# A change to a kernel

A Trainium2 kernel in raw Bass. Each change is traced through the code before it is run; then its result is given, and at the end why.

## The inputs

From the reference program:

~~~python
kernel_name = 'mk_adaln_attn_ffn_d1_seqx_r8_677b2c'
~~~

The reference program's inputs, by name, type and shape:

~~~text
x: float32 [32, 32, 512]
itok_B_0_7: int32 [32]
itok_B_2182_4065: int32 [32]
itok_Bx16_0_63: int32 [32, 16]
itok_B_207_1644: int32 [32]
_lenS: int32 [32]
L0_cond_W_sess: float32 [8, 32, 64]
L0_cond_b_sess: float32 [8, 64]
L0_cond_W2: float32 [64, 32]
L0_cond_b2: float32 [32]
L0_attn_w_down: float32 [128, 512]
L0_attn_b_down: float32 [128]
L0_attn_w_up: float32 [512, 128]
L0_attn_b_up: float32 [512]
L0_attn_gate1: float32 []
L0_attn_hy_in_w: float32 [552, 128]
L0_attn_hy_conv_w: float32 [288, 1, 7]
L0_attn_hy_conv_b: float32 [288]
L0_attn_hy_dt_bias: float32 [4]
L0_attn_hy_A_log: float32 [4]
L0_attn_hy_D: float32 [4]
L0_attn_hy_fcD_w: float32 [4, 256]
L0_attn_hy_norm_w: float32 [256]
L0_attn_hy_out_w: float32 [128, 256]
L0_cond2_Wq: float32 [4096, 512]
L0_cond2_Wk: float32 [1024, 512]
L0_cond2_Wv: float32 [1024, 512]
L0_cond2_Wo: float32 [512, 4096]
L0_cond2_q_norm_w: float32 [128]
L0_cond2_k_norm_w: float32 [128]
L0_cond2_k_cache: float32 [64, 32, 8, 128]
L0_cond2_v_cache: float32 [64, 32, 8, 128]
L0_ffn_Wq: float32 [64, 512]
L0_ffn_Wr: float32 [48, 64]
L0_ffn_aux_keys: float32 [128, 64]
L0_ffn_aux_values: float32 [128, 512]
L0_ffn_Wvd: float32 [32, 512]
L0_ffn_Wvu: float32 [512, 32]
L0_ffn_Wu1: float32 [128, 512]
L0_ffn_bu1: float32 [128]
L0_ffn_Wu2: float32 [1, 128]
L0_ffn_bu2: float32 [1]
L0_ffn_gate_w1: float32 []
L0_ffn_gate_bias: float32 []
L0_ffn_log_rel: float32 [128]
~~~

## The kernel

This version passes the check below. Parts that the changes do not touch are left out, as marked.

~~~python
from contextlib import ExitStack
import numpy as np
import concourse.bass as bass
from concourse import mybir
F32 = mybir.dt.float32
F16 = mybir.dt.float16
I32 = mybir.dt.int32
ACT = mybir.ActivationFunctionType
ALU = mybir.AluOpType
AXX = mybir.AxisListType.X
ds = bass.ds
P = 128
B, S, HID = 32, 32, 512
TOK = B * S
HALF = TOK // 2
KC = HID // P
SESS, CHID = 8, 64
DM, DIN, DST, NH, DCONV = 128, 256, 16, 4, 7
PADL = S + DCONV - 1
D, HQ, HK = 128, 32, 8
REP = HQ // HK
PAGES, NPP = 64, 16
LC = NPP * S
LK = LC + S
BOT, RDIM, NSLOT, TOPK, VB = 64, 48, 128, 8, 32
SCALE = 1.0 / float(np.sqrt(D))
THETA = 10000.0
TILES = TOK // P
BPT = P // S
PACK_A = [
# ... lines 31 to 37 left out
PACK_B = [
    ("ident", P), ("iota", LC),
]
PACK_C = [
# ... lines 42 to 45 left out
def columns(pack):
    at, out = 0, {}
    for name, n in pack:
        out[name] = (at, n)
        at += n
    return out, at
COL_A, COLS_A = columns(PACK_A)
COL_B, COLS_B = columns(PACK_B)
COL_C, COLS_C = columns(PACK_C)
PI2_A, PI2_B = 6.28125, 0.0019350051879882812
PI2_C = float(2 * np.pi - PI2_A - PI2_B)
ROUND = 12582912.0
PI = 3.1415925
NEG = -1e30
EPS_HYDRA, EPS_QK = 1e-5, 1e-6
INTS = 4 * B
NPAIR = B // 2
NCHAIN = 44
KTILES, VTILES, QTILES = 16, 16, 16
WCOLS = 512
WTILES = 8
WSCALE = 256.0
QTURNS = 4
WSLOTS = [("wkT", n) for n in range(2)] + [("wvT", n) for n in range(2)] + [("wqT", n) for n in range(HK)]
UNITS = B * HK
def adaln_attention_ffn(nc, t):
    with ExitStack() as ctx:
        def sem(name):
            return ctx.enter_context(nc.semaphore(name))
        def sb(stack, name, shape, dt=F32):
            return stack.enter_context(nc.sbuf_tensor(name, shape, dt))
        psum = ctx.enter_context(nc.psum_tensor("psum", [P, 8, 512], F32))
        def bank(n):
            return psum[:, n, :]
        pkb = sb(ctx, "pkb", [P, COLS_B])
        x2T = sb(ctx, "x2T", [P, KC, TOK])
        ints = sb(ctx, "ints", [P, INTS], I32)
# ... lines 83 to 89 left out
        with ExitStack() as c1:
            wland = sb(c1, "wland", [P, 2, KC, WCOLS])
            w16 = sb(c1, "w16", [P, 2, 2, KC, WCOLS], F16)
            tabs = sb(c1, "tabs", [P, 4, TOK])
            with ExitStack() as s1:
                pka = sb(s1, "pka", [P, COLS_A])
                xmid = sb(s1, "xmid", [P, TOK])
                u = sb(s1, "u", [P, TOK])
                with ExitStack() as st:
                    xc = sb(st, "xc", [2 * S, NPAIR, HID])
                    wgat = sb(st, "wgat", [2 * S, NPAIR, P])
                    wst = sb(st, "wst", [2 * S, 2, P])
                    cmask = sb(st, "cmask", [2 * S, NPAIR])
                    tmask = sb(st, "tmask", [P, KC, B])
                    onehot = sb(st, "onehot", [SESS, B])
                    bias1 = sb(st, "bias1", [P, NPAIR])
                    hbuf = sb(st, "hbuf", [P, 2, HID])
                    condT = sb(st, "condT", [P, KC, TOK])
                    ang = sb(st, "ang", [P, TOK])
                    turns = sb(st, "turns", [P, 2, TOK])
                with ExitStack() as st:
# ... lines 111 to 114 left out
                    Bt = sb(st, "Bt", [DST, TOK])
                    Ct = sb(st, "Ct", [DST, TOK + 2])
                    zs = sb(st, "zs", [P, 2, TOK])
                    xtok = sb(st, "xtok", [P, TILES, DIN])
                    dtv = sb(st, "dtv", [P, 5, TILES * 2 * NH])
                    dtd = sb(st, "dtd", [P, 4, TILES * NH])
                    negA = sb(st, "negA", [P, NH])
                    Rm = sb(st, "Rm", [P, 2, TILES * NH, S])
                    E = sb(st, "E", [P, TILES * NH, S])
                    W12 = sb(st, "W12", [P, 2, TILES, S])
                    M = sb(st, "M", [P, TILES * NH, P])
                    yb = sb(st, "yb", [P, 2, TOK])
                    rb = sb(st, "rb", [P, 2, HALF])
                    outw = sb(st, "outw", [P, 2, DM])
                    alpha = sb(st, "alpha", [P, 3])
            T12 = Rm
            with ExitStack() as st:
                KT = sb(st, "KT", [P, PAGES * HK * S])
                x16 = sb(st, "x16", [P, 2, KC, TOK], F16)
                stage = sb(st, "stage", [P, 4, REP * HALF])
                ab = sb(st, "ab", [P, 3, 2, HALF])
# ... lines 136 to 153 left out
        with ExitStack() as st:
# ... lines 155 to 167 left out
            AV = sb(st, "AV", [NSLOT, VB])
# ... lines 169 to 180 left out
        def A(name, rows=P, lo=0):
            a, n = COL_A[name]
            return pka[lo:lo + rows, a:a + n]
        def G(name, rows=P, lo=0):
            a, n = COL_B[name]
            return pkb[lo:lo + rows, a:a + n]
        def C(name, rows=P, lo=0):
            a, n = COL_C[name]
            return pkc[lo:lo + rows, a:a + n]
        s_pka, s_pkb, s_x, s_ids, s_xT = sem("s_pka"), sem("s_pkb"), sem("s_x"), sem("s_ids"), sem("s_xT")
        s_wz, s_gather = sem("s_wz"), sem("s_gather")
        s_prep, s_bias = sem("s_prep"), sem("s_bias")
        s_masks = sem("s_masks")
        s_wst = sem("s_wst")
        s_h1, s_g1 = sem("s_h1"), sem("s_g1")
        s_co, s_ca, s_cT = sem("s_co"), sem("s_ca"), sem("s_cT")
        s_dn, s_xm = sem("s_dn"), sem("s_xm")
        s_xc = sem("s_xc")
        s_ang, s_sin, s_tab = sem("s_ang"), sem("s_sin"), sem("s_tab")
        s_hz, s_hzs = sem("s_hz"), sem("s_hzs")
# ... lines 201 to 209 left out
        s_al, s_hf, s_up, s_x2 = sem("s_al"), sem("s_hf"), sem("s_up"), sem("s_x2")
        s_w, s_wh, s_wl = [sem("s_w0"), sem("s_w1")], sem("s_wh"), sem("s_wl")
# ... lines 212 to 234 left out
        block = ctx.enter_context(nc.Block())
        def after(eng, sem, value):
            if not isinstance(value, int) or value > 0:
                eng.wait_ge(sem, value)
        def page_number(eng, b, n):
            return eng.value_load(table[0:1, ds(NPP * b + n, 1)], min_val=0, max_val=PAGES - 1)
        def bc(ap, axis, shape):
            return ap.unsqueeze(axis).to_broadcast(shape)
        def score(j):
            return psum[:, 2 * (j % 2):2 * (j % 2) + 2, :].rearrange("p a n -> p (a n)")[:, 0:LK]
        def by_batch(ap):
            return ap.rearrange("p (b s) -> p b s", s=S)
        ko = [stage[:, 2 * h:2 * h + 2, :].rearrange("p a n -> p (a n)").rearrange("p (b g s) -> p b g s", g=HK, s=S)
# ... lines 248 to 250 left out
        ksq = [vo[:, n, :] for n in range(2)]
        diag = [vo[:, 2 + n, :].rearrange("p (a c) -> p a c", c=P) for n in range(2)]
        def landed(par, h):
            return oland[:, par, B // 2 * h:B // 2 * (h + 1)].rearrange("p b (r s) -> p b r s", r=REP)
        def head_major(part, h):
            return part[:, :, HALF * h:HALF * h + HALF].rearrange("p r (b s) -> p b r s", s=S)
        @block.sync
        def _(sp):
            sp.dma_start(ints[:, :], t["ints"]).then_inc(s_ids, 16)
            sp.dma_start(pka[:, :], t["packa"]).then_inc(s_pka, 16)
            xv = t["x"].rearrange("(p j) c w -> (j c) p w", j=2)
            for j in range(2):
                sp.dma_start(xc[S * j:S * j + S, :, :],
                             t["x"].rearrange("(p j) c w -> j c p w", j=2)[j]).then_inc(s_x, 16)
            sp.wait_ge(s_ids, 16)
            sp.wait_ge(s_wz, 1)
            with sp.Fori(0, NPAIR) as p:
                for j in range(2):
                    sid = sp.value_load(ints[0:1, ds(2 * p + j, 1)], min_val=0, max_val=SESS - 1)
                    sp.dma_start(wgat[S * j:S * j + S, ds(p, 1), CHID * j:CHID * j + CHID],
                                 t["wsess"][ds(sid, 1), :, :].rearrange("a c h -> c a h")).then_inc(s_gather, 16)
            sp.dma_start(x2T[:, :, :], t["xT"].rearrange("(k p) n -> p k n", p=P)).then_inc(s_xT, 16)
            sp.dma_start(pkb[:, :], t["packb"]).then_inc(s_pkb, 16)
            sp.dma_start(table[:, :], t["table"]).then_inc(s_ids, 16)
            def load_weights(n):
                if n >= 2:
                    sp.wait_ge(s_wh, n - 1)
                    sp.wait_ge(s_wl, n - 1)
                name, at = WSLOTS[n]
                sp.dma_start(wland[:, n % 2], t[name].rearrange("(k p) n -> p k n", p=P)[:, :, WCOLS * at:WCOLS * at + WCOLS]).then_inc(s_w[n % 2], 16)
            for n in range(3):
                load_weights(n)
# ... lines 283 to 307 left out
            def load_keys(b, par):
                after(sp, s_sc, 8 * b - 8)
                sp.dma_start(qring[:, par, :], t["q_s"][ds(b, 1)].rearrange("a p n -> p (a n)")).then_inc(s_in[par], 16)
                sp.dma_start(kring[:, par, NPP, :], t["k_s"][ds(b, 1)].rearrange("a p n -> p (a n)")).then_inc(s_in[par], 16)
            def load_values(b, par):
                after(sp, s_pv, 8 * b - 8)
                sp.dma_start(vring[0:S, par, BPT, :], t["v_s"][ds(S * b, S), :]).then_inc(s_v[par], 16)
                for n in range(NPP):
                    page = page_number(sp, b, n)
                    sp.dma_start(vring[S * (n % BPT):S * (n % BPT) + S, par, n // BPT, :],
                                 pages[ds(page, 1)].rearrange("a s n -> s (a n)")).then_inc(s_v[par], 16)
            def store(b, par):
                sp.wait_ge(s_ov, 8 * b + 8)
                sp.dma_start(t["o_s"][ds(b, 1)].rearrange("a p n -> p (a n)"), oring[:, par, :]).then_inc(s_ost[par], 16)
# ... lines 322 to 340 left out
            def load_output_weights(g):
                sp.dma_start(wolands[g % 2][:, :, :],
                             t["woT"][REP * D * g:REP * D * (g + 1), :].rearrange("(h p) n -> p h n", p=P)).then_inc(s_wo[g % 2], 16)
            def load_outputs(g, lo, hi, done):
                sp.dma_start(oland[:, g % 2, lo:hi, :], ov[:, lo:hi, P * g:P * g + P]).then_inc(done[g % 2], 16)
# ... lines 346 to 372 left out
        def _(pool):
# ... lines 374 to 389 left out
            pool.memset(Ct[:, TOK + 1:TOK + 2], 0.0).then_inc(s_hz, 1)
            pool.memset(M[:, :, :], 0.0).then_inc(s_hz, 1)
            with pool.Fori(0, 2) as i:
                pool.wait_ge(s_W, 16 * i + 16)
                pool.wait_ge(s_seg, 2 * i + 2)
                w4 = bc(W12[:, 1], 2, [P, TILES, NH, S])
                d4 = bc(dtd[:, 1].rearrange("p (a h) -> p a h", h=NH), 3, [P, TILES, NH, S])
                pool.tensor_tensor(T12[:, 1].rearrange("p (a h) s -> p a h s", h=NH), w4, d4, ALU.mult).then_inc(s_T, 1)
                pool.wait_ge(s_T, 3 * i + 2)
                pool.tensor_tensor(T12[:, 0], T12[:, 0], T12[:, 1], ALU.add).then_inc(s_T, 1)
            pool.wait_ge(s_x2, 2 * KC)
            for n in range(2 * KC):
                h, k = n // KC, n % KC
                sl = slice(HALF * h, HALF * h + HALF)
                pool.wait_ge(s_xh, n + 1)
                pool.tensor_tensor(x16[:, 1, k, sl], x2T[:, k, sl], x16[:, 0, k, sl], ALU.subtract).then_inc(s_xl, 1)
            for n in range(KTILES):
                pool.wait_ge(s_ab, n + 1)
                pool.tensor_tensor(ab[:, n % 3, 0, :], ab[:, n % 3, 0, :], ab[:, n % 3, 1, :], ALU.add).then_inc(s_add, 1)
            with pool.Fori(0, QTURNS) as i:
                for n in range(QTILES):
# ... lines 411 to 414 left out
                    pool.tensor_tensor(qor[m % 2][:, :, r, :], by_batch(ab[:, n % 2, 0, :]),
                                       by_batch(ab[:, n % 2, 1, :]), ALU.add).then_inc(s_po, 1)
            def normalise(n, slot):
                pool.wait_ge(s_rc, n + 1)
                pool.sem_inc(s_seen, 1)
                pool.tensor_scalar(prob[:, slot, :], prob[:, slot, :], ri[:, slot:slot + 1], 1.0,
                                   ALU.mult, ALU.mult).then_inc(s_pn, 1)
            normalise(0, 0)
            normalise(1, 1)
            def pool_turn(i):
                for j in range(16):
                    n = 16 * i + j
                    if not (isinstance(i, int) and n + 2 >= UNITS):
                        normalise(n + 2, (j + 2) % 4)
            pool_turn(0)
            with pool.Fori(1, 15) as i:
                pool_turn(i)
            pool_turn(15)
            pool.wait_ge(s_hT, TILES)
            pool.tensor_tensor(x2T[:, :, :], x2T[:, :, :], hT[:, :, :], ALU.add).then_inc(s_fa, 1)
        @block.scalar
        def _(act):
            with act.Fori(0, 2) as h:
                for p in range(8):
                    n = 8 * h + p
                    if p == 0:
                        act.wait_ge(s_prep, 9)
                    act.wait_ge(s_h1, n + 1)
                    if p >= 2:
                        act.wait_ge(s_co, KC * (n - 1))
                    act.activation(hbuf[:, p % 2, :], bank(p % 2), ACT.Gelu,
                                   bias=bias1[:, ds(n, 1)]).then_inc(s_g1, 1)
                act.wait_ge(s_dn, h + 1)
                act.activation(xmid[:, :].rearrange("p (s b) -> p b s", b=B)[:, ds(16 * h, 16), :],
                               by_batch(bank(6)), ACT.Gelu, bias=A("bdown")).then_inc(s_xm, 1)
            act.wait_ge(s_ang, 2)
            for n in range(2):
                act.activation(turns[:, n, :], turns[:, n, :], ACT.Sin).then_inc(s_sin, 1)
            def split_weights(n, par):
                par %= 2
                act.wait_ge(s_w[par], 8 * n + 16 - 8 * par)
                after(act, s_pj, WTILES * (n - 1))
                act.activation(w16[:, par, 0], wland[:, par], ACT.Copy, scale=WSCALE).then_inc(s_wh, 1)
            split_weights(0, 0)
            act.wait_ge(s_hz, 5)
            act.activation(alpha[:, 0:1], A("gate1"), ACT.Sigmoid).then_inc(s_al, 1)
            act.activation(negA[:, :], A("alog"), ACT.Exp).then_inc(s_al, 1)
            with act.Fori(0, 2) as i:
                for n, (dst, c) in enumerate([(bcpad, None), (xpad, 0), (xpad, 1)]):
                    for h in range(2):
                        act.wait_ge(s_pr, 6 * i + 2 * n + h + 1)
                        src = bank(2 * n + h)[0:3 * DST] if c is None else bank(2 * n + h)
                        out = bcpad[:, 16 * h:16 * h + 16, DCONV - 1:] if c is None else \
                            xpad[:, c, 16 * h:16 * h + 16, DCONV - 1:]
                        act.activation(out, by_batch(src), ACT.Copy).then_inc(s_xp, 1)
                act.wait_ge(s_nv, i + 1)
                act.activation(dtv[:, 2, :], dtv[:, 1, :], ACT.Exp).then_inc(s_ey, 1)
                for n in range(4):
                    act.wait_ge(s_zp, 4 * i + n + 1)
# ... lines 474 to 479 left out
                for h in range(2):
                    act.wait_ge(s_seg, 2 * i + h + 1)
                    act.activation(E[:, 16 * h:16 * h + 16, :], by_batch(bank(h)), ACT.Exp).then_inc(s_E, 1)
                for c in range(2):
                    act.wait_ge(s_cv, 3 * i + c + 2)
# ... lines 485 to 489 left out
                act.wait_ge(s_yz, 4 * i + 4)
                for c in range(2):
                    act.activation(cacc[:, c, :], yb[:, c, :], ACT.Square).then_inc(s_ysq, 1)
                for h in range(2):
                    act.wait_ge(s_rr, 2 * i + h + 1)
                    act.activation(rb[:, h, :], rb[:, h, :], ACT.Sqrt).then_inc(s_rb, 1)
            act.wait_ge(s_x2, 2 * KC)
            for n in range(2 * KC):
                h, k = n // KC, n % KC
                sl = slice(HALF * h, HALF * h + HALF)
                act.activation(x16[:, 0, k, sl], x2T[:, k, sl], ACT.Copy).then_inc(s_xh, 1)
            def key_rms(n):
                act.wait_ge(s_ss, n + 1)
                act.activation(kms[:, n, :], bank(6 + n % 2)[:, 0:4], ACT.Sqrt, bias=eps_qk[:, :]).then_inc(s_kr1, 1)
            for n in range(KTILES):
                act.wait_ge(s_pj, n + 1)
                if n >= 2:
                    act.wait_ge(s_ss, n - 1)
                act.activation(ksq[n % 2], bank(n % 4), ACT.Square, scale=1 / WSCALE).then_inc(s_sq, 1)
                if n % WTILES == 1:
                    split_weights(n // WTILES + 1, n // WTILES + 1)
# ... lines 511 to 515 left out
            for n in range(VTILES):
                act.wait_ge(s_pj, KTILES + n + 1)
                if n >= 4:
                    act.wait_ge(s_vst[n % 4], 16 * (n // 4))
                act.activation(vo[:, n % 4, :], bank(n % 4), ACT.Copy, scale=1 / WSCALE).then_inc(s_ve, 1)
                if n % WTILES == 1:
                    split_weights(3 + n // WTILES, 3 + n // WTILES)
            act.wait_ge(s_kst, 32)
            def act_queries(i):
                for n in range(QTILES):
                    m, r = n // 4, n % 4
                    act.wait_ge(s_pj, KTILES + VTILES + QTILES * i + n + 1)
                    if r == 0:
                        act.wait_ge(s_ss, KTILES + 4 * i + m - 1)
                    act.activation(sqr[m % 2][:, :, r, :], by_batch(bank(n % 4)), ACT.Square, scale=1 / WSCALE).then_inc(s_sq, 1)
                    slot = 4 + 2 * i + n // WTILES
                    if n % WTILES == 1 and not (isinstance(i, int) and slot == len(WSLOTS) - 1):
                        split_weights(slot + 1, n // WTILES + 1)
# ... lines 534 to 538 left out
            def exponentials(n, col, slot):
                act.wait_ge(s_nb, n + 1)
                act.activation(prob[:, slot, :], prob[:, slot, :], ACT.Exp, bias=nb[:, slot:slot + 1],
                               scale=rq[:, col], accum_out=rs[:, slot:slot + 1]).then_inc(s_ex, 1)
# ... lines 543 to 595 left out
            act.wait_ge(s_ler, 1)
            act.activation(sm[:, 1, :], bank(6)[:, 0:TILES], ACT.Sigmoid, bias=C("fbu2")).then_inc(s_sg, 1)
            act.wait_ge(s_ga, 1)
            act.activation(sm[:, 4, :], sm[:, 3, :], ACT.Sigmoid, bias=C("fgb"), scale=C("fgw")).then_inc(s_gb, 1)
            act.wait_ge(s_am, 1)
            for n in range(TILES):
# ... lines 602 to 610 left out
        def _(dve):
            done = [0]
            def prep(ins):
                done[0] += 1
                ins.then_inc(s_prep, 1)
                dve.wait_ge(s_prep, done[0])
            dve.wait_ge(s_ids, 16)
            prep(dve.tensor_copy(intf[:, :], ints[:, :]))
            dve.wait_ge(s_pka, 16)
            dve.tensor_scalar(onehot[:, :], intf[0:SESS, 0:B], A("sessidx", SESS), None, ALU.is_equal).then_inc(s_masks, 1)
            for j in range(2):
                dve.tensor_scalar(cmask[S * j:S * j + S, :], intf[S * j:S * j + S, B + j:2 * B:2],
# ... lines 623 to 627 left out
            dve.wait_ge(s_prep, done[0])
            dve.wait_ge(s_bias, 1)
            for j in range(2):
                dve.tensor_copy(bias1[CHID * j:CHID * j + CHID, :], bank(7)[CHID * j:CHID * j + CHID, j:B:2]).then_inc(s_prep, 1)
            done[0] += 2
            dve.wait_ge(s_prep, done[0])
            dve.wait_ge(s_gather, 16 * B)
            with dve.Fori(0, 2) as h:
                for p in range(8):
                    n = 8 * h + p
                    if p >= 2:
                        dve.wait_ge(s_h1, n - 1)
                    dve.tensor_scalar(wst[:, p % 2, :], wgat[:, ds(n, 1), :].rearrange("p a n -> p (a n)"),
                                      cmask[:, ds(n, 1)], None, ALU.mult).then_inc(s_wst, 1)
                for k in range(KC):
                    dve.wait_ge(s_co, 8 * KC * h + 7 * KC + k + 1)
                    out = condT[:, k, ds(HALF * h, HALF)].rearrange("p (b s) -> p b s", s=S)
                    dve.tensor_tensor(out, by_batch(bank(2 + k)), bc(A("b2"), 1, [P, 16, S]), ALU.add).then_inc(s_ca, 1)
                    dve.wait_ge(s_ca, KC * h + k + 1)
                    dve.tensor_tensor(out, out, bc(tmask[:, k, ds(16 * h, 16)], 2, [P, 16, S]),
                                      ALU.mult).then_inc(s_cT, 1)
            prep(dve.tensor_tensor(by_batch(ang[:, :]), bc(intf[:, 3 * B:4 * B], 2, [P, B, S]),
                                   bc(A("srow"), 1, [P, B, S]), ALU.add))
            prep(dve.tensor_scalar(ang[:, :], ang[:, :], A("invf"), None, ALU.mult))
            for n in range(2):
                tn = turns[:, n, :]
                count = condT[:, n, :]
                if n == 0:
                    dve.wait_ge(s_xc, 2 * KC)
                    dve.wait_ge(s_dn, 2)
                prep(dve.tensor_scalar(count, ang[:, :], float(1 / (2 * np.pi)), 0.25 * n, ALU.mult, ALU.add))
                prep(dve.tensor_scalar(count, count, ROUND, ROUND, ALU.add, ALU.subtract))
                prep(dve.scalar_tensor_tensor(out=tn, in0=count, scalar=-PI2_A, in1=ang[:, :], op0=ALU.mult, op1=ALU.add))
                prep(dve.scalar_tensor_tensor(out=tn, in0=count, scalar=-PI2_B, in1=tn, op0=ALU.mult, op1=ALU.add))
                prep(dve.scalar_tensor_tensor(out=tn, in0=count, scalar=-PI2_C, in1=tn, op0=ALU.mult, op1=ALU.add))
                if n == 1:
                    prep(dve.tensor_scalar(tn, tn, float(np.pi / 2), None, ALU.add))
                dve.tensor_scalar(tn, tn, PI, -PI, ALU.min, ALU.max).then_inc(s_ang, 1)
            for n in range(4):
                sine = n % 2
                dve.wait_ge(s_sin, 2 - sine)
                dve.tensor_scalar(tabs[:, n, :], turns[:, 1 - sine, :], A("qnw") if n < 2 else A("knw"),
                                  A("sign") if sine else 1 / WSCALE, ALU.mult, ALU.mult).then_inc(s_tab, 1)
            def split_weights(n, par):
                par %= 2
                dve.wait_ge(s_wh, n + 1)
                dve.scalar_tensor_tensor(out=w16[:, par, 1], in0=wland[:, par], scalar=WSCALE, in1=w16[:, par, 0],
                                         op0=ALU.mult, op1=ALU.subtract).then_inc(s_wl, 1)
            split_weights(0, 0)
            dve.wait_ge(s_xm, 2)
            dve.wait_ge(s_al, 2)
            prep(dve.tensor_scalar(negA[:, :], negA[:, :], -1.0, None, ALU.mult))
            prep(dve.tensor_scalar(alpha[:, 1:2], alpha[:, 0:1], 1.0, None, ALU.add))
            prep(dve.tensor_scalar(alpha[:, 2:3], alpha[:, 0:1], -1.0, 1.0, ALU.mult, ALU.add))
            for c in range(2):
                prep(dve.tensor_scalar(outw[:, c, :], A("outw")[:, DM * c:DM * c + DM], A("normw")[:, c:c + 1],
                                       None, ALU.mult))
            dve.wait_ge(s_hz, 5)
            dve.tensor_copy(u[:, :], xmid[:, :]).then_inc(s_u, 1)
            ta = "p (a h) -> p a h"
            with dve.Fori(0, 2) as i:
                steps = [0]
                def step(ins):
                    steps[0] += 1
                    ins.then_inc(s_hd, 1)
                    dve.wait_ge(s_hd, NCHAIN * i + steps[0])
# ... lines 694 to 698 left out
                def convolve(src, w, dst):
                    out = dst.rearrange("p (a s) -> p a s", s=S)
                    step(dve.tensor_scalar(out, src[:, :, 0:S], w[:, 0:1], None, ALU.mult))
                    for k in range(1, DCONV):
                        ins = dve.scalar_tensor_tensor(out=out, in0=src[:, :, k:k + S], scalar=w[:, k:k + 1],
                                                       in1=out, op0=ALU.mult, op1=ALU.add)
                        if k < DCONV - 1:
                            step(ins)
                    ins.then_inc(s_cv, 1)
# ... lines 708 to 726 left out
                for d, side in enumerate(("before", "after")):
                    dve.tensor_tensor(Rm[:, d], bc(dtd[:, 2 + d, :], 2, [P, TILES * NH, S]),
                                      bc(A(side), 1, [P, TILES * NH, S]), ALU.mult).then_inc(s_R, 1)
                dve.wait_ge(s_xp, 6 * i + 4)
                convolve(xpad[:, 0], A("convx")[:, 0:DCONV], cacc[:, 0, :])
                for d, side in enumerate(("before", "after")):
                    for m in range(2):
                        dve.wait_ge(s_GG, 4 * i + 2 * d + m + 1)
                        src = bank((6, 4)[d] + m).rearrange("p (a c) -> p a c", a=4)
                        for q in range(BPT):
                            lo = S * q
                            dve.tensor_tensor(W12[lo:lo + S, d, 4 * m:4 * m + 4, :], src[lo:lo + S, :, lo:lo + S],
                                              bc(A(side, S, lo), 1, [S, 4, S]), ALU.mult).then_inc(s_W, 1)
                dve.wait_ge(s_xp, 6 * i + 6)
                convolve(xpad[:, 1], A("convx")[:, DCONV:2 * DCONV], cacc[:, 1, :])
                dve.wait_ge(s_W, 16 * i + 16)
                dve.wait_ge(s_seg, 2 * i + 2)
                dve.tensor_tensor(T12[:, 0].rearrange("p (a h) s -> p a h s", h=NH),
                                  bc(W12[:, 0], 2, [P, TILES, NH, S]),
                                  bc(dtd[:, 0].rearrange(ta, h=NH), 3, [P, TILES, NH, S]), ALU.mult).then_inc(s_T, 1)
                dve.wait_ge(s_T, 3 * i + 3)
                dve.wait_ge(s_E, 2 * i + 2)
                for q in range(BPT):
                    lo = S * q
                    dve.tensor_tensor(M[lo:lo + S, :, lo:lo + S], T12[lo:lo + S, 0], E[lo:lo + S], ALU.mult).then_inc(s_M, 1)
                for n in range(4):
                    c, h = n // 2, n % 2
                    sl = slice(HALF * h, HALF * h + HALF)
                    dve.wait_ge(s_r, 4 * i + n + 1)
# ... lines 756 to 771 left out
                    dve.wait_ge(s_rb, 2 * i + h + 1)
                    ins = dve.tensor_tensor(u[:, sl], bank(6 + h), rb[:, h, :], ALU.mult)
                    if h == 0:
                        step(ins)
                ins.then_inc(s_u, 1)
                assert steps[0] == NCHAIN, steps
            dve.wait_ge(s_u, 3)
            prep(dve.tensor_scalar(u[:, :], u[:, :], alpha[:, 2:3], None, ALU.mult))
            dve.scalar_tensor_tensor(out=u[:, :], in0=xmid[:, :], scalar=alpha[:, 1:2], in1=u[:, :],
                                     op0=ALU.mult, op1=ALU.add).then_inc(s_hf, 1)
            for n in range(2 * KC):
                h, k = n // KC, n % KC
                sl = slice(HALF * h, HALF * h + HALF)
                dve.wait_ge(s_up, n + 1)
                if n == 0:
                    dve.wait_ge(s_xc, 2 * KC)
                dve.scalar_tensor_tensor(out=x2T[:, k, sl], in0=bank(n), scalar=A("bup")[:, k:k + 1],
                                         in1=x2T[:, k, sl], op0=ALU.add, op1=ALU.add).then_inc(s_x2, 1)
            def rotate(tile, slot, h, tab):
                sl = slice(HALF * h, HALF * h + HALF)
                dve.tensor_tensor(ab[:, slot, 0, :], tile, tabs[:, tab, sl], ALU.mult).then_inc(s_ab0, 1)
                dve.tensor_tensor(ab[0:64, slot, 1, :], tile[64:P], tabs[64:P, tab + 1, sl], ALU.mult).then_inc(s_ab0, 1)
                dve.tensor_tensor(ab[64:P, slot, 1, :], tile[0:64], tabs[0:64, tab + 1, sl], ALU.mult).then_inc(s_ab, 1)
            def key_diagonal(n):
                dve.wait_ge(s_kr1, n + 1)
                prep(dve.reciprocal(kms[:, n, :], kms[:, n, :]))
                if n >= 2:
                    dve.wait_ge(s_kb, n - 1)
                dve.tensor_tensor(diag[n % 2], bc(G("ident"), 1, [P, 4, P]), bc(kms[:, n, :], 2, [P, 4, P]),
                                  ALU.mult).then_inc(s_kr2, 1)
            def normalise_key(n):
                h, g = n // 4 % 2, 4 * (n // 8) + n % 4
                dve.wait_ge(s_add, n + 1)
                dve.wait_ge(s_kb, n + 1)
                dve.tensor_tensor(ko[h][:, :, g, :], by_batch(ab[:, n % 3, 0, :]), by_batch(bank(4 + n % 2)),
                                  ALU.mult).then_inc(s_po, 1)
# ... lines 808 to 821 left out
            def copy_page(par, n, page):
                dve.tensor_copy(kring[:, par, n, :], KT[:, ds(page * (HK * S), HK * S)]).then_inc(s_kc, 1)
            def dve_queries(i):
                for n in range(QTILES):
# ... lines 826 to 845 left out
            def cached_mask(b):
                dve.tensor_scalar(mask[:, 0:LC], G("iota"), b, NEG, ALU.is_ge, ALU.mult).then_inc(s_msk, 1)
            def col(tensor, n):
                return tensor[:, n:n + 1] if isinstance(n, int) else tensor[:, ds(n, 1)]
            def masked_max(n, b, j):
                slot = j % 4
                if j % 8 == 0:
                    after(dve, s_mx, n)
                    cached_mask(col(intf, 3 * B + b))
                    dve.wait_ge(s_msk, b + 2)
                dve.wait_ge(s_sc, n + 1)
                after(dve, s_tp, n - 3)
                dve.sem_inc(s_seen, 1)
                dve.tensor_tensor_reduce(out=prob[:, slot, :], in0=score(j), in1=mask[:, :], scale=1.0,
                                         scalar=-3e38, op0=ALU.add, op1=ALU.max,
                                         accum_out=mx[:, slot:slot + 1]).then_inc(s_mx, 1)
            def exponent_bias(n, j):
                slot = j % 4
                dve.wait_ge(s_mx, n + 1)
                dve.tensor_tensor(nb[:, slot:slot + 1], mx[:, slot:slot + 1], col(nrq, n), ALU.mult).then_inc(s_nb, 1)
            def inverse(n, j):
                dve.wait_ge(s_ex, n + 1)
                dve.reciprocal(ri[:, j % 4:j % 4 + 1], rs[:, j % 4:j % 4 + 1]).then_inc(s_rc, 1)
# ... lines 869 to 981 left out
            def encoder_out(n, p):
                pe.wait_ge(s_g1, n + 1)
                for k in range(KC):
                    pe.matmul(bank(2 + k)[:, 2 * S * p:2 * S * p + 2 * S], lhsT=hbuf[:, p % 2, P * k:P * k + P],
                              rhs=A("w2"), start=True, stop=True).then_inc(s_co, 1)
# ... lines 987 to 1083 left out
            def project(out, operands):
                for k in range(KC):
                    for a, b in ((0, 0), (0, 1), (1, 0)):
                        lhsT, rhs = operands(k, a, b)
                        mm = pe.matmul(out, lhsT=lhsT, rhs=rhs, start=(k == 0 and a + b == 0), stop=(k == KC - 1 and a == 1))
                mm.then_inc(s_pj, 1)
            def next_weights(n):
                pe.wait_ge(s_wh, n + 1)
                pe.wait_ge(s_wl, n + 1)
            def key_squares(n):
                pe.wait_ge(s_sq, n + 1)
                if n >= 2:
                    pe.wait_ge(s_kr1, n - 1)
                for c in range(4):
                    mm = pe.matmul(bank(6 + n % 2)[:, c:c + 1], lhsT=ksq[n % 2][:, P * c:P * c + P], rhs=mean_d[:, :],
                                   start=True, stop=True)
                mm.then_inc(s_ss, 1)
            def spread_key_scale(n):
                pe.wait_ge(s_kr2, n + 1)
                if n >= 2:
                    pe.wait_ge(s_po, n - 1)
                pe.matmul(bank(4 + n % 2), lhsT=ones[:, :], rhs=diag[n % 2].rearrange("p a c -> p (a c)"),
                          start=True, stop=True).then_inc(s_kb, 1)
# ... lines 1107 to 1136 left out
            def query_squares(i, m, part):
                h = m % 2
                if part == 0:
                    pe.wait_ge(s_sq, KTILES + QTILES * i + 4 * m + 4)
                for b in range(4 * part, 4 * part + 4):
                    c = 2 * i + (HK * (16 * h + b) + m // 2)
                    mm = pe.matmul(bank(7)[:, c:c + 1] if isinstance(i, int) else bank(7)[:, ds(c, 1)],
                                   lhsT=sqr[h][:, b].rearrange("p r s -> p (r s)"), rhs=mean_d[:, :], start=True, stop=True)
                if part == 3:
                    mm.then_inc(s_ss, 1)
# ... lines 1147 to 1165 left out
            def scores(n, b, j):
                par, g = j // 8 % 2, j % 8
                turn = b // 2 if isinstance(b, int) else None
                if g == 0:
                    pe.wait_ge(s_in[par], 32 * (b // 2) + 32 if isinstance(b, int) else 16 * b + 32 - 16 * par)
                    pe.wait_ge(s_kc, NPP * b + NPP)
                after(pe, s_mx, n - 1)
                q = qring[:, par, P * g:P * g + P]
                s = score(j)
                pe.matmul(s[:, 0:LC].rearrange("p (a c) -> p a c", c=S), lhsT=q,
                          rhs=kring[:, par, 0:NPP, S * g:S * g + S], start=True, stop=True)
                pe.matmul(s[:, LC:LK], lhsT=q, rhs=kring[:, par, NPP, S * g:S * g + S], start=True, stop=True).then_inc(s_sc, 1)
            def transposes(n, j):
                slot = j % 4
                pe.wait_ge(s_pn, n + 1)
                after(pe, s_pt, n - 1)
                after(pe, s_ov, n - 1)
                pe.transpose(bank(6 + j % 2)[0:S, P:2 * P], prob[:, slot, LC:LK], G("ident"))
                for c in range(BPT):
                    mm = pe.transpose(bank(4 + j % 2)[:, P * c:P * c + P], prob[:, slot, P * c:P * c + P], G("ident"))
                mm.then_inc(s_tp, 1)
# ... lines 1187 to 1201 left out
            def pe_turn(i):
                for j in range(16):
                    n = 16 * i + j
                    first = isinstance(i, int) and n == 0
                    transposes(n, j)
                    if not first:
                        jj = (j - 1) % 16
                        weighted(n - 1, 2 * i + jj // 8 if j > 0 else 2 * i - 1, jj)
                    if not (isinstance(i, int) and n + 3 >= UNITS):
                        scores(n + 3, 2 * i + (j + 3) // 8, j + 3)
# ... lines 1212 to 1218 left out
            def turn_tokens(n):
                pe.wait_ge(s_ht, n + 1)
                for k in range(KC):
                    mm = pe.transpose(bank(n)[:, P * k:P * k + P], htok[:, n, P * k:P * k + P], G("ident"))
                mm.then_inc(s_htt, 1)
# ... lines 1224 to 1305 left out
def kernel(x, itok_B_0_7, itok_B_2182_4065, itok_Bx16_0_63, itok_B_207_1644, _lenS, L0_cond_W_sess, L0_cond_b_sess,
# ... lines 1307 to 1315 left out
    def rows(a):
        a = np.asarray(a)
        return a.reshape(-1, P, a.shape[1]).transpose(1, 0, 2).reshape(P, -1)
    def every(a):
        a = np.asarray(a).reshape(1, -1)
        return np.broadcast_to(a, (P, a.shape[1]))
    def pack(cols, total, parts):
        out = np.zeros((P, total), f)
        for name, (at, n) in cols.items():
            a = np.asarray(parts[name])
            assert a.shape[1] == n, (name, a.shape, n)
            out[:a.shape[0], at:at + n] = a
        return out
# ... lines 1329 to 1333 left out
    def spread(a):
        out = np.zeros((3 * DST, a.shape[1]), f)
        out[0:DST], out[2 * DST:] = a[0:DST], a[DST:]
        return out
# ... lines 1338 to 1340 left out
    parts_a = {
# ... lines 1342 to 1345 left out
        "invf": np.tile(1.0 / THETA ** (np.arange(0, D, 2, dtype=f) / D), 2)[:, None],
# ... lines 1347 to 1371 left out
    ints = np.concatenate([np.asarray(a) for a in (itok_B_0_7, _lenS, itok_B_2182_4065, itok_B_207_1644)])
# ... lines 1373 to 1383 left out
    t = {k: nc.dram_tensor(f"in_{k}", v.shape, mybir.dt.from_np(v.dtype), kind="ExternalInput").ap() for k, v in ins.items()}
    for k, shape in (("q_s", (B, D, HQ * S)), ("k_s", (B, D, HK * S)), ("v_s", (TOK, HK * D)), ("o_s", (B, D, HQ * S))):
        t[k] = nc.dram_tensor(k, shape, F32, kind="Internal").ap()
    t["out"] = nc.dram_tensor("out", (HID, TOK), F32, kind="ExternalOutput").ap()
# ... lines 1388 to 1391 left out
~~~

## The check

Each version is built for the chip and then run in the instruction-level simulator with its race detector on. The run must end, and the outputs must be finite and agree with the reference within bounds. A version can fail by a data race, a semaphore race, a deadlock, NaN or inf, wrong values, a read of memory that it has not written, or a refusal by the build. The simulator fills memory that was never written with NaN and refuses most reads of bytes that still belong to an earlier tile.

## Change 1, to the kernel above

~~~diff
--- before.py
+++ after.py
@@ -188,7 +188,7 @@
             a, n = COL_C[name]
             return pkc[lo:lo + rows, a:a + n]
         s_pka, s_pkb, s_x, s_ids, s_xT = sem("s_pka"), sem("s_pkb"), sem("s_x"), sem("s_ids"), sem("s_xT")
-        s_wz, s_gather = sem("s_wz"), sem("s_gather")
+        s_wz, s_gather = sem("s_wz"), [sem(f"s_gather{q}") for q in range(4)]
         s_prep, s_bias = sem("s_prep"), sem("s_bias")
         s_masks = sem("s_masks")
         s_wst = sem("s_wst")
@@ -254,6 +254,11 @@
             return oland[:, par, B // 2 * h:B // 2 * (h + 1)].rearrange("p b (r s) -> p b r s", r=REP)
         def head_major(part, h):
             return part[:, :, HALF * h:HALF * h + HALF].rearrange("p r (b s) -> p b r s", s=S)
+        def gather(eng, j, q):
+            with eng.Fori(4 * q, 4 * q + 4) as p:
+                sid = eng.value_load(ints[0:1, ds(2 * p + j, 1)], min_val=0, max_val=SESS - 1)
+                eng.dma_start(wgat[S * j:S * j + S, ds(p, 1), CHID * j:CHID * j + CHID],
+                              t["wsess"][ds(sid, 1), :, :].rearrange("a c h -> c a h")).then_inc(s_gather[q], 16)
         @block.sync
         def _(sp):
             sp.dma_start(ints[:, :], t["ints"]).then_inc(s_ids, 16)
@@ -264,11 +269,8 @@
                              t["x"].rearrange("(p j) c w -> j c p w", j=2)[j]).then_inc(s_x, 16)
             sp.wait_ge(s_ids, 16)
             sp.wait_ge(s_wz, 1)
-            with sp.Fori(0, NPAIR) as p:
-                for j in range(2):
-                    sid = sp.value_load(ints[0:1, ds(2 * p + j, 1)], min_val=0, max_val=SESS - 1)
-                    sp.dma_start(wgat[S * j:S * j + S, ds(p, 1), CHID * j:CHID * j + CHID],
-                                 t["wsess"][ds(sid, 1), :, :].rearrange("a c h -> c a h")).then_inc(s_gather, 16)
+            for q in range(4):
+                gather(sp, 0, q)
             sp.dma_start(x2T[:, :, :], t["xT"].rearrange("(k p) n -> p k n", p=P)).then_inc(s_xT, 16)
             sp.dma_start(pkb[:, :], t["packb"]).then_inc(s_pkb, 16)
             sp.dma_start(table[:, :], t["table"]).then_inc(s_ids, 16)
@@ -434,6 +436,16 @@
             pool.tensor_tensor(x2T[:, :, :], x2T[:, :, :], hT[:, :, :], ALU.add).then_inc(s_fa, 1)
         @block.scalar
         def _(act):
+            act.wait_ge(s_ids, 16)
+            act.wait_ge(s_wz, 1)
+            for q in range(4):
+                gather(act, 1, q)
+            act.wait_ge(s_pka, 16)
+            act.activation(negA[:, :], A("alog"), ACT.Exp).then_inc(s_al, 1)
+            act.activation(alpha[:, 0:1], A("gate1"), ACT.Sigmoid).then_inc(s_al, 1)
+            act.wait_ge(s_ang, 2)
+            for n in range(2):
+                act.activation(turns[:, n, :], turns[:, n, :], ACT.Sin).then_inc(s_sin, 1)
             with act.Fori(0, 2) as h:
                 for p in range(8):
                     n = 8 * h + p
@@ -447,18 +459,12 @@
                 act.wait_ge(s_dn, h + 1)
                 act.activation(xmid[:, :].rearrange("p (s b) -> p b s", b=B)[:, ds(16 * h, 16), :],
                                by_batch(bank(6)), ACT.Gelu, bias=A("bdown")).then_inc(s_xm, 1)
-            act.wait_ge(s_ang, 2)
-            for n in range(2):
-                act.activation(turns[:, n, :], turns[:, n, :], ACT.Sin).then_inc(s_sin, 1)
             def split_weights(n, par):
                 par %= 2
                 act.wait_ge(s_w[par], 8 * n + 16 - 8 * par)
                 after(act, s_pj, WTILES * (n - 1))
                 act.activation(w16[:, par, 0], wland[:, par], ACT.Copy, scale=WSCALE).then_inc(s_wh, 1)
-            split_weights(0, 0)
-            act.wait_ge(s_hz, 5)
-            act.activation(alpha[:, 0:1], A("gate1"), ACT.Sigmoid).then_inc(s_al, 1)
-            act.activation(negA[:, :], A("alog"), ACT.Exp).then_inc(s_al, 1)
+            act.wait_ge(s_hz, 4)
             with act.Fori(0, 2) as i:
                 for n, (dst, c) in enumerate([(bcpad, None), (xpad, 0), (xpad, 1)]):
                     for h in range(2):
@@ -493,6 +499,7 @@
                 for h in range(2):
                     act.wait_ge(s_rr, 2 * i + h + 1)
                     act.activation(rb[:, h, :], rb[:, h, :], ACT.Sqrt).then_inc(s_rb, 1)
+            split_weights(0, 0)
             act.wait_ge(s_x2, 2 * KC)
             for n in range(2 * KC):
                 h, k = n // KC, n % KC
@@ -631,30 +638,12 @@
                 dve.tensor_copy(bias1[CHID * j:CHID * j + CHID, :], bank(7)[CHID * j:CHID * j + CHID, j:B:2]).then_inc(s_prep, 1)
             done[0] += 2
             dve.wait_ge(s_prep, done[0])
-            dve.wait_ge(s_gather, 16 * B)
-            with dve.Fori(0, 2) as h:
-                for p in range(8):
-                    n = 8 * h + p
-                    if p >= 2:
-                        dve.wait_ge(s_h1, n - 1)
-                    dve.tensor_scalar(wst[:, p % 2, :], wgat[:, ds(n, 1), :].rearrange("p a n -> p (a n)"),
-                                      cmask[:, ds(n, 1)], None, ALU.mult).then_inc(s_wst, 1)
-                for k in range(KC):
-                    dve.wait_ge(s_co, 8 * KC * h + 7 * KC + k + 1)
-                    out = condT[:, k, ds(HALF * h, HALF)].rearrange("p (b s) -> p b s", s=S)
-                    dve.tensor_tensor(out, by_batch(bank(2 + k)), bc(A("b2"), 1, [P, 16, S]), ALU.add).then_inc(s_ca, 1)
-                    dve.wait_ge(s_ca, KC * h + k + 1)
-                    dve.tensor_tensor(out, out, bc(tmask[:, k, ds(16 * h, 16)], 2, [P, 16, S]),
-                                      ALU.mult).then_inc(s_cT, 1)
             prep(dve.tensor_tensor(by_batch(ang[:, :]), bc(intf[:, 3 * B:4 * B], 2, [P, B, S]),
                                    bc(A("srow"), 1, [P, B, S]), ALU.add))
             prep(dve.tensor_scalar(ang[:, :], ang[:, :], A("invf"), None, ALU.mult))
             for n in range(2):
                 tn = turns[:, n, :]
-                count = condT[:, n, :]
-                if n == 0:
-                    dve.wait_ge(s_xc, 2 * KC)
-                    dve.wait_ge(s_dn, 2)
+                count = tabs[:, n, :]
                 prep(dve.tensor_scalar(count, ang[:, :], float(1 / (2 * np.pi)), 0.25 * n, ALU.mult, ALU.add))
                 prep(dve.tensor_scalar(count, count, ROUND, ROUND, ALU.add, ALU.subtract))
                 prep(dve.scalar_tensor_tensor(out=tn, in0=count, scalar=-PI2_A, in1=ang[:, :], op0=ALU.mult, op1=ALU.add))
@@ -663,18 +652,6 @@
                 if n == 1:
                     prep(dve.tensor_scalar(tn, tn, float(np.pi / 2), None, ALU.add))
                 dve.tensor_scalar(tn, tn, PI, -PI, ALU.min, ALU.max).then_inc(s_ang, 1)
-            for n in range(4):
-                sine = n % 2
-                dve.wait_ge(s_sin, 2 - sine)
-                dve.tensor_scalar(tabs[:, n, :], turns[:, 1 - sine, :], A("qnw") if n < 2 else A("knw"),
-                                  A("sign") if sine else 1 / WSCALE, ALU.mult, ALU.mult).then_inc(s_tab, 1)
-            def split_weights(n, par):
-                par %= 2
-                dve.wait_ge(s_wh, n + 1)
-                dve.scalar_tensor_tensor(out=w16[:, par, 1], in0=wland[:, par], scalar=WSCALE, in1=w16[:, par, 0],
-                                         op0=ALU.mult, op1=ALU.subtract).then_inc(s_wl, 1)
-            split_weights(0, 0)
-            dve.wait_ge(s_xm, 2)
             dve.wait_ge(s_al, 2)
             prep(dve.tensor_scalar(negA[:, :], negA[:, :], -1.0, None, ALU.mult))
             prep(dve.tensor_scalar(alpha[:, 1:2], alpha[:, 0:1], 1.0, None, ALU.add))
@@ -682,8 +659,36 @@
             for c in range(2):
                 prep(dve.tensor_scalar(outw[:, c, :], A("outw")[:, DM * c:DM * c + DM], A("normw")[:, c:c + 1],
                                        None, ALU.mult))
-            dve.wait_ge(s_hz, 5)
+            def rope_tables():
+                for n in range(4):
+                    sine = n % 2
+                    dve.wait_ge(s_sin, 2 - sine)
+                    dve.tensor_scalar(tabs[:, n, :], turns[:, 1 - sine, :], A("qnw") if n < 2 else A("knw"),
+                                      A("sign") if sine else 1 / WSCALE, ALU.mult, ALU.mult).then_inc(s_tab, 1)
+            for h in range(2):
+                for p in range(8):
+                    n = 8 * h + p
+                    if p % 4 == 0:
+                        dve.wait_ge(s_gather[n // 4], 16 * 8)
+                    after(dve, s_h1, n - 1)
+                    dve.tensor_scalar(wst[:, p % 2, :], wgat[:, n, :], cmask[:, n:n + 1], None, ALU.mult).then_inc(s_wst, 1)
+                if h == 0:
+                    rope_tables()
+                for k in range(KC):
+                    dve.wait_ge(s_co, 8 * KC * h + 7 * KC + k + 1)
+                    out = condT[:, k, HALF * h:HALF * h + HALF].rearrange("p (b s) -> p b s", s=S)
+                    dve.tensor_tensor(out, by_batch(bank(2 + k)), bc(A("b2"), 1, [P, 16, S]), ALU.add).then_inc(s_ca, 1)
+                    dve.wait_ge(s_ca, KC * h + k + 1)
+                    dve.tensor_tensor(out, out, bc(tmask[:, k, 16 * h:16 * h + 16], 2, [P, 16, S]),
+                                      ALU.mult).then_inc(s_cT, 1)
+            def split_weights(n, par):
+                par %= 2
+                dve.wait_ge(s_wh, n + 1)
+                dve.scalar_tensor_tensor(out=w16[:, par, 1], in0=wland[:, par], scalar=WSCALE, in1=w16[:, par, 0],
+                                         op0=ALU.mult, op1=ALU.subtract).then_inc(s_wl, 1)
+            dve.wait_ge(s_xm, 2)
             dve.tensor_copy(u[:, :], xmid[:, :]).then_inc(s_u, 1)
+            dve.wait_ge(s_xc, 2 * KC)
             ta = "p (a h) -> p a h"
             with dve.Fori(0, 2) as i:
                 steps = [0]
@@ -746,6 +751,7 @@
                                   bc(dtd[:, 0].rearrange(ta, h=NH), 3, [P, TILES, NH, S]), ALU.mult).then_inc(s_T, 1)
                 dve.wait_ge(s_T, 3 * i + 3)
                 dve.wait_ge(s_E, 2 * i + 2)
+                dve.wait_ge(s_hz, 5)
                 for q in range(BPT):
                     lo = S * q
                     dve.tensor_tensor(M[lo:lo + S, :, lo:lo + S], T12[lo:lo + S, 0], E[lo:lo + S], ALU.mult).then_inc(s_M, 1)
@@ -775,6 +781,7 @@
                         step(ins)
                 ins.then_inc(s_u, 1)
                 assert steps[0] == NCHAIN, steps
+            split_weights(0, 0)
             dve.wait_ge(s_u, 3)
             prep(dve.tensor_scalar(u[:, :], u[:, :], alpha[:, 2:3], None, ALU.mult))
             dve.scalar_tensor_tensor(out=u[:, :], in0=xmid[:, :], scalar=alpha[:, 1:2], in1=u[:, :],
~~~

### Trace

1. The diff, hunk by hunk.
- `s_gather` becomes four semaphores, one per quarter of the pairs.
- A helper `gather(eng, j, q)` issues four DMAs into `wgat`, each adding 16 to `s_gather[q]`.
- SP issues j=0 and ACT issues j=1.
- ACT's start gains the gathers, then `negA` Exp, `alpha` Sigmoid and the two Sins. These left their old places, and ACT now waits `s_hz` 4 where it waited 5.
- ACT `split_weights(0, 0)` moves behind the hydra loop.
- DVE: the angle chain moves ahead of the encoder, with `count = tabs[:, n, :]` in place of `condT`. The `negA`, `alpha` and `outw` preparation also moves ahead.
- DVE: the encoder loop is unrolled, with `rope_tables()` inside h=0. A wait on `s_xc` is added before the hydra loop, `s_hz` 5 moves to just before `M`, and `split_weights` moves behind the loop.

2. Are the gather counts right? `gather(sp, 0, q)` runs p = 4q..4q+3, so 4 DMAs give 64; ACT gives another 64. `dve.wait_ge(s_gather[n // 4], 16 * 8)` waits for 128, the full total, at n = 0, 4, 8 and 12, and pairs 4q..4q+3 are the ones read next. The Trainium skill's DMA page says only the full increment of a DMA means its data landed, and 128 is the full sum. ACT reads `ints` after `s_ids` 16. The table DMA, the other incrementer, is issued by SP after its own `sp.wait_ge(s_ids, 16)`, so it cannot fill that count early. The halves go to different partitions and columns, and both engines wait on `s_wz`. Closed.

3. Does the early ACT sequence hang? ACT waits `s_ang` 2 before the Gelus. DVE reaches both `s_ang` increments through `prep` steps; the last PE input it needs there is `s_bias`, which also preceded the Gelus before the change. The wait `s_al` 2 on DVE follows, and ACT issues both increments without any DVE result. ACT's Gelu at n=0 waits `s_prep` 9 and `s_h1` 1. DVE then writes `wst` for n=0 and 1 freely, and `after(dve, s_h1, n - 1)` gives no wait at n=1 and 1 at n=2, as before. `rope_tables` needs only `s_sin`, issued before the Gelus. No cycle in the printed lines.

4. The scratch `tabs` for `count`: 4 x 1024 fp32 in c1, outside both inner stacks. `tabs[:, 0]` and `tabs[:, 1]` hold counts until each `s_ang` increment. `rope_tables` waits `s_sin`, which follows `s_ang` 2, so the counts are dead before the overwrite.

5. Moved `split_weights`: SP's `load_weights(2)` waits `s_wh` 1 and `s_wl` 1, now met after the hydra loop. ACT's first half follows its last Sqrt (`s_rb`), and DVE's half follows its last `s_u`. Neither needs SP's third load. SP lines 283 to 307 after it are left out and are not guessed at.

6. Next the lifetime of buffers written early. `negA`, `alpha` and `outw` are declared in the second `st` stack, opened after the first `st` has closed, so both stacks start at the same address. Before the change, ACT wrote `negA` after `act.wait_ge(s_xm...)`-side work, namely behind both Gelu halves and `s_hz` 5. Now it writes it first. Do those bytes belong to a live buffer of the first stack?

7. A correction to step 6: ACT had no wait on `s_xm`; it produces that semaphore. The old ordering was the Gelu loop, `s_ang` 2 and `s_hz` 5. `s_ang` 2 then followed `s_xc` 2*KC, `s_dn` 2 and DVE's last use of `condT` as the scratch `count`, so `condT` was dead by that point.

8. First-stack offsets in bytes per partition: `xc` 0 to 32768, `wgat` to 40960, `wst` to 41984, `cmask` to 42048, `tmask` to 42560, `onehot` to 42688, `bias1` to 42752, `hbuf` to 46848, `condT` to 63232, `ang` to 67328, `turns` to 75520.

9. Second-stack offsets: lines 111 to 114 are left out. `bcpad`, `xpad` and `cacc` appear in no printed declaration and are used in the printed lines with shapes giving 32*38*4 = 4864, 9728 and 8192, together 22784. From `Bt` to `dtd`: 4096 + 4104 + 8192 + 8192 + 1280 + 512 = 26376. With those three there, `negA` begins at 49160, before any padding. A fourth buffer of 4096 bytes would put it at 53256, again before any padding. Both lie inside `condT` (46848 to 63232). Before any padding, the first is `condT[:, 0, 578:582]`, the second `condT[:, 1, 578:582]`. Hidden buffers of about 36856 bytes or more would be needed to leave `condT`, and about 49144 to leave the stack. The exact address rests on hidden lines, but the known buffers place it in `condT`.

10. `outw` and `alpha`: after `negA` come 16 + 8192 + 4096 + 2048 + 16384 + 8192 + 4096 = 43024 bytes, so `outw` starts near 92184 and `alpha` near 93208. Both are past 75520, so their early writes hit nothing of the first stack.

11. Run `negA` by hand. ACT writes exp(alog), `s_al` reaches 1, then 2. DVE waits `s_al` 2 and negates `negA` under `prep`. Then DVE runs the encoder, and at h=1 writes `condT[:, k, 512:1024]`, tokens 578 to 581 included, through `tensor_tensor(out, ...)` twice. This overwrites all four heads of `negA` on all 128 partitions. No later line rewrites `negA`. Its use lies in the left-out hydra lines; the printed preparation has no other purpose, and `dtd` and the segment sums need it as decay.

12. Is this caught as a race instead? ACT's write precedes DVE's through `s_al`; DVE's negation precedes its `condT` write through `s_prep`; later uses by DVE follow `s_ca` and `s_xc` waits. Everything is ordered, so the clobber is silent. The values are finite condition activations, of either sign or zero, not -exp(alog).

13. Remaining places. `dve.wait_ge(s_xc, 2 * KC)` precedes the hydra writes over `condT`. `s_hz` 5 still precedes the `M` products. The Pool waits before its memsets are in lines 374 to 389, left out, so whether they rest on `s_tab` (which now fires before h=1) is not settled.

14. Forecast: the sure candidate is `negA` overwritten by `condT`, giving finite but wrong decay in both hydra passes, so the output would differ from the reference. A Pool memset race is possible but unseen and ranks below. If the simulator attributes the bytes to the other buffer, the same fault would show as a stale read.

Verdict before the run: it gives wrong values (chance of passing: 14 in 100).

### Result

The version read memory that it had not written, or went out of bounds.

~~~text
RuntimeError: Attempt to read data for sbuf tensor negA (id: 43) accessed memory that's potentially conflicting with
  - condT (line 76, 
~~~

## Trying a fix

Steps 9 and 11 found this: the message's read is of `negA` (id 43), and the conflicting owner is `condT` (line 76, where the message is cut). `negA` needs bytes outside the first inner stack; declaring it in `s1` keeps the early Exp. By step 10, `outw` and `alpha` clear the first stack.

~~~diff
--- before.py
+++ after.py
@@ -96,4 +96,5 @@
                 xmid = sb(s1, "xmid", [P, TOK])
                 u = sb(s1, "u", [P, TOK])
+                negA = sb(s1, "negA", [P, NH])
                 with ExitStack() as st:
                     xc = sb(st, "xc", [2 * S, NPAIR, HID])
@@ -119,5 +120,4 @@
                     dtv = sb(st, "dtv", [P, 5, TILES * 2 * NH])
                     dtd = sb(st, "dtd", [P, 4, TILES * NH])
-                    negA = sb(st, "negA", [P, NH])
                     Rm = sb(st, "Rm", [P, 2, TILES * NH, S])
                     E = sb(st, "E", [P, TILES * NH, S])
~~~

In `s1`, `negA` stays allocated beside both inner stacks, so no `condT` write can reach it. It adds 16 bytes, before any padding, to the first stack's total and leaves the second's as it was. `outw` stays well past `turns`. The risk is a fault hidden by this one: the Pool memsets' waits are left out, and `s_tab` now completes before the second half of the encoder. That leaves some doubt, but the declaration itself should be sound. Chance of passing: 83 in 100.

The patched version passed the check.

The run confirms that moving one declaration ends the refused read and fits the space; it was not run on a chip. The patch cures the fault and keeps every part of the change, including ACT's early Exp, at 16 bytes of the first stack before any padding. It shows no fault in this run from the Pool memsets that the forecast doubted, though their waits stay unprinted. That `outw` and `alpha` clear the first stack was reckoned with the buffers of the left-out lines 111 to 114; the passing run shows no clash there.

## Why change 1 failed

The rule comes from the check's text: most reads through one buffer's name of bytes that another buffer wrote last are refused, and here that held even though semaphores order every access. The reading instruction is likely in the left-out hydra lines, since the printed negation runs before any `condT` write.

In the passing kernel both writes of `negA` came after `act.wait_ge(s_ang, 2)`, and DVE raised `s_ang` to 2 only after its last use of `condT`, the scratch `count = condT[:, n, :]` included. The change puts both writes of `negA` before the encoder, whose writes of `condT` then land on them.

A chip would be harmed: the two names share bytes, and the decay would be an activation (not run).

The trace in hindsight. Steps 6 to 11 reach the real cause, and their byte sums recount correctly: 49160, 53256, 92184 and 93208 hold on the buffers they assume, before any padding. The message confirms the clash with `condT`, not the exact address.

Step 12 went wrong for this check: "Everything is ordered, so the clobber is silent." It asked only whether a race exists. The check as printed also "refuses most reads of bytes that still belong to an earlier tile", and ordering does not excuse that. Step 14 noted that "the same fault would show as a stale read" yet ranked wrong values first, although the refusal stops the run before outputs are compared.

Step 6 misstates ACT as waiting on `s_xm`; step 7 corrects it.

The Pool race of step 13 was left open. The patched version leaves those lines unchanged and raised no race in the simulator, while the waits remain unprinted.

To carry over. When a write moves ahead of another phase, check whether its buffer's stack reuses space that the phase still reads or writes. In this check, most reads of a tensor after another tensor has overwritten its bytes are refused, before any comparison of values, even where the overwrite is ordered.
